# A change to a kernel

A Trainium2 kernel in raw Bass. Each change is traced through the code before it is run; then its result is given, and at the end why.

## The inputs

From the reference program:

~~~python
kernel_name = 'mk_macaron_d1_jaxref_r8_6c8691'
~~~

The reference program's inputs, by name, type and shape:

~~~text
L0_attn_x: float32 [2, 1024, 128]
L0_attn_Wq: float32 [128, 128]
L0_attn_Wk: float32 [128, 128]
L0_attn_Wv: float32 [128, 128]
L0_attn_Wo: float32 [128, 128]
L0_ffn_Wqkv: float32 [6, 128, 3072]
L0_ffn_q_scale: float32 [6, 64]
L0_ffn_k_scale: float32 [6, 64]
L0_ffn_Wo: float32 [6, 1024, 128]
L0_ffn_ln_g: float32 [6, 128]
L0_ffn_ln_b: float32 [6, 128]
L0_ffn_W1: float32 [6, 128, 682]
L0_ffn_b1: float32 [6, 682]
L0_ffn_W2: float32 [6, 341, 128]
L0_ffn_b2: float32 [6, 128]
~~~

## The kernel

This version passes the check below. Parts that the changes do not touch are left out, as marked.

~~~python
from contextlib import ExitStack
import numpy as np
import concourse.bass as bass
from concourse import mybir
FP32 = mybir.dt.float32
BF16 = mybir.dt.bfloat16
INT32 = mybir.dt.int32
ALU = mybir.AluOpType
ACT = mybir.ActivationFunctionType
AX_X = mybir.AxisListType.X
P = 128
BATCH, SEQ, DIM = 2, 1024, 128
DEPTH, HEADS, DHEAD = 6, 16, 64
WINDOW = 32
INNER = HEADS * DHEAD
FF = int(DIM * 4 * 2 / 3)
FFB = [P, P, FF - 2 * P]
TILES = BATCH * SEQ // P
PAIRS = TILES // 2
TPB = SEQ // P
PADDED = WINDOW + SEQ
KEYS = 64 + WINDOW
QUAD = 4 * KEYS
BODIES = DEPTH * PAIRS
# ... lines 25 to 48 stand in the diff
def known(eng, value):
    return value if isinstance(value, int) else eng.snap(value)
def pair_column(n):
    p = n % PAIRS
    return p * (2 * P) + p // (PAIRS // 2) * WINDOW + WINDOW
# ... lines 54 to 60 left out
def spread(ap, shape):
    return ap.unsqueeze(2).broadcast_to(shape)
class Rsqrt:
# ... lines 64 to 67 left out
    def step(self):
        e, k = self.eng, self.k
        if k:
            e.wait_ge(self.done, self.count + k)
        if k == 0:
            i = e.tensor_scalar(self.xc, self.x, 1e-24, None, ALU.max)
        elif k == 1:
            i = e.tensor_scalar(self.y.bitcast(INT32), self.xc.bitcast(INT32), -0.5, RSQRT_MAGIC, ALU.mult, ALU.add)
        elif k % 3 == 2:
            i = e.scalar_tensor_tensor(self.a, self.y, -0.5, self.y, ALU.mult, ALU.mult)
        elif k % 3 == 0:
            i = e.tensor_tensor(self.b, self.a, self.xc, ALU.mult)
        else:
            i = e.scalar_tensor_tensor(self.y, self.b, 1.5, self.y, ALU.add, ALU.mult)
        i.then_inc(self.done, 1)
        self.k += 1
    def rest(self):
        while self.k < STEPS:
            self.step()
def layernorm_to_columns(nc, base, xT, ident, psum, name):
    with ExitStack() as ctx:
        sb = lambda n, s: ctx.enter_context(nc.sbuf_tensor(f"{name}_{n}", s, FP32))
        sem = lambda n: ctx.enter_context(nc.semaphore(f"{name}_{n}"))
        centred, square = sb("centred", [P, TILES, DIM]), sb("square", [P, TILES, DIM])
        mean, var, varc = sb("mean", [P, TILES]), sb("var", [P, TILES]), sb("varc", [P, TILES])
        rstd, ta, tb = sb("rstd", [P, TILES]), sb("ta", [P, TILES]), sb("tb", [P, TILES])
        stats, newton, normed, turned, evacuated = (sem(x) for x in ("stats", "newton", "normed", "turned", "evacuated"))
        block = ctx.enter_context(nc.Block())
        @block.vector
        def _(dve):
            full = [P, TILES, DIM]
# ... lines 99 to 126 left out
def add_half_of_columns(nc, base, xT, ident, psum, name):
    with ExitStack() as ctx:
        sem = lambda n: ctx.enter_context(nc.semaphore(f"{name}_{n}"))
# ... lines 130 to 144 left out
def stack(nc, dram, const, xT, psum, name):
# ... lines 146 to 148 left out
    with ctx:
        def sb(n, shape, dt=FP32):
            return ctx.enter_context(nc.sbuf_tensor(f"{name}_{n}", shape, dt))
        def sem(n):
            return ctx.enter_context(nc.semaphore(f"{name}_{n}"))
        w_qkv = sb("w_qkv", [P, 3 * INNER])
        w_o = sb("w_o", [P, INNER // P, DIM])
        w_1 = sb("w_1", [P, 2 * FF])
        w_2 = sb("w_2", [P, 3, DIM])
        ffn_cols = sb("ffn_cols", [P, 9])
        qk_scales = sb("qk_scales", [P, 4 * DHEAD])
        x1T = sb("x1T", [P, BATCH * PADDED])
# ... lines 161 to 170 stand in the diff
        qT = sb("qT", [P, 8, P])
        kT = sb("kT", [P, 2, 8, 2, WINDOW + P])
        v_tok = sb("v_tok", [P, 2, INNER])
        v_win = sb("v_win", [KEYS, 2, 2, INNER])
        top = sb("top", [P, HEADS])
        shifted = sb("shifted", [P, 4, QUAD])
        probs = sb("probs", [P, 4, QUAD])
        total, rtotal = sb("total", [P, HEADS]), sb("rtotal", [P, HEADS])
        probs_n = sb("probs_n", [P, 4, QUAD])
        pT = sb("pT", [KEYS, 4, 4 * P])
        oT = sb("oT", [P, 8, 2 * P])
# ... lines 182 to 188 stand in the diff
        xnT = sb("xnT", [P, 2 * P])
        up = sb("up", [P, 3, 2 * P])
        gate = sb("gate", [P, 3, 2 * P])
        hidden = sb("hidden", [P, 3, 2 * P])
        y2 = sb("y2", [P, 2 * P])
        proj_full, s_full, tr_full = sem("proj_full"), sem("s_full"), sem("tr_full")
        tr_evac, v_evac, squared, exp_done = sem("tr_evac"), sem("v_evac"), sem("squared"), sem("exp_done")
        zeroed = sem("zeroed")
# ... lines 197 to 219 stand in the diff
                sp.dma_start(w_1[:], dram["W1"][bass.ds(l, 1), :, :].rearrange("o p n -> p (o n)")).then_inc(ffn_loaded, 16)
                sp.dma_start(w_2[:, 0:2, :], dram["W2"][bass.ds(l, 1), 0:2 * P, :].rearrange("o (j p) n -> p (o j) n", p=P)).then_inc(ffn_loaded, 16)
                sp.dma_start(w_2[0:FFB[2], 2, :], dram["W2"][bass.ds(l, 1), 2 * P:FF, :].rearrange("o p n -> p (o n)")).then_inc(ffn_loaded, 16)
                sp.dma_start(ffn_cols[:], dram["ffn_cols"][bass.ds(l, 1), :, :].rearrange("o p n -> p (o n)")).then_inc(ffn_loaded, 16)
            def move_v(n, s):
                wait(sp, v_evac, 2 * (2 * n + s) + 2)
                now, before = v_tok[:, s, :], v_tok[:, 1 - s, :]
# ... lines 227 to 252 left out
            with sp.Fori(1, DEPTH - 1) as l:
                layer(l, False, False)
            layer(DEPTH - 1, False, True)
        @block.tensor
        def _(pe):
            def project(i, c):
# ... lines 259 to 270 stand in the diff
            def scores(n, s, q):
                i = 2 * n + s
                wait(pe, s_sub, 4 * i + q - 1)
                if q == 0:
                    pe.wait_ge(tr_evac, job(n, "AB"[s] + "KT0") + 1)
                    wait(pe, kprev_done, i)
# ... lines 277 to 286 left out
                last.then_inc(s_full, 1)
            def tenant(n, name):
                wait(pe, tr_evac, job(n, name) - 2)
                return psum[:, bank_of(n, name), :]
# ... lines 291 to 332 stand in the diff
                last.then_inc(tr_full, 1)
            def ffn_columns(n):
                bank = tenant(n, "B*XN")
                pe.wait_ge(xn_done, n)
                for t in range(2):
                    last = nc.tensor.transpose(bank[:, t * P:(t + 1) * P], xn_tok[:, t, :], ident[:])
                last.then_inc(tr_full, 1)
            def ffn_up(n, j):
                bank = tenant(n, f"B*H{j}")
                if j == 0:
                    pe.wait_ge(tr_evac, job(n, "B*XN") + 1)
                    pe.wait_ge(ffn_loaded, (n - 1) // PAIRS * 64 + 64)
                m = FFB[j]
                nc.tensor.matmul(bank[0:m, 0:2 * P], w_1[:, j * P:j * P + m], xnT[:], start=True, stop=True, skip_group_check=True)
                nc.tensor.matmul(bank[0:m, 2 * P:4 * P], w_1[:, FF + j * P:FF + j * P + m], xnT[:],
                                 start=True, stop=True, skip_group_check=True).then_inc(tr_full, 1)
            def ffn_down(n):
                bank = tenant(n, "B*FO")
                pe.wait_ge(hidden_done, 3 * n)
                for j, m in enumerate(FFB):
                    last = nc.tensor.matmul(bank[:, 0:2 * P], w_2[0:m, j, :], hidden[0:m, j, :], start=(j == 0), stop=(j == 2))
                last.then_inc(tr_full, 1)
            def turn(n):
                first = isinstance(n, int) and n == 0
# ... lines 357 to 404 stand in the diff
                ffn_up(BODIES, j)
            ffn_down(BODIES)
        @block.scalar
        def _(act):
            def evac(n, name):
                act.wait_ge(tr_full, job(n, name) + 1)
                return psum[:, bank_of(n, name), :]
            def evac_q(n, s, half):
                bank = evac(n, "AB"[s] + f"QT{half}")
                wait(act, s_full, 4 * (2 * n + s))
                nc.scalar.activation(qT[:, 4 * half:4 * half + 4, :], bank.rearrange("p (j t) -> p j t", j=4),
                                     ACT.Copy).then_inc(tr_evac, 1)
            def evac_k(n, s, half):
                bank = evac(n, "AB"[s] + f"KT{half}").rearrange("p (j t) -> p j t", j=4)
                act.wait_ge(zeroed, 2)
                for h2 in range(2):
                    r = slice(64 * h2, 64 * h2 + 64)
# ... lines 422 to 452 stand in the diff
                act.wait_ge(ffn_loaded, (n - 1) // PAIRS * 64 + 64)
                nc.scalar.activation(xnT[:], bank[:, 0:2 * P], ACT.Identity, bias=ffn_cols[:, 1:2], scale=ffn_cols[:, 0:1]).then_inc(tr_evac, 1)
            def evac_up(n, j):
                m = FFB[j]
                bank = evac(n, f"B*H{j}")
                wait(act, hidden_done, 3 * (n - 1))
                nc.scalar.activation(gate[0:m, j, :], bank[0:m, 2 * P:4 * P], ACT.Gelu, bias=ffn_cols[0:m, 5 + j:6 + j])
                nc.scalar.activation(up[0:m, j, :], bank[0:m, 0:2 * P], ACT.Identity, bias=ffn_cols[0:m, 2 + j:3 + j]).then_inc(tr_evac, 1)
            def evac_down(n):
                bank = evac(n, "B*FO")
                wait(act, x2_done, n - 1)
                nc.scalar.activation(y2[:], bank[:, 0:2 * P], ACT.Identity, bias=ffn_cols[:, 8:9]).then_inc(tr_evac, 1)
            def turn(n):
                first = isinstance(n, int) and n == 0
# ... lines 467 to 505 stand in the diff
                evac_up(BODIES, j)
            evac_down(BODIES)
        @block.vector
        def _(dve):
# ... lines 510 to 513 left out
            def top_of(n, s, q):
                dve.wait_ge(s_full, 4 * (2 * n + s) + q + 1)
                dve.tensor_reduce(top[:, 4 * q:4 * q + 4], heads4(s_bank(q)), AX_X, ALU.max).then_inc(max_done, 1)
            def subtract_top(n, s, q):
                i = 2 * n + s
                dve.wait_ge(max_done, 4 * i + q + 1)
# ... lines 520 to 534 stand in the diff
                if c == 0:
                    dve.wait_ge(tables_done, i + 1)
                wait(dve, qk_normed, 4 * (i - 1) + c + 1)
                straight_c = straight[:, c, :].rearrange("p (h d) -> p h d", d=DHEAD)
                crossed_c = crossed[:, c, :].rearrange("p (h d) -> p h d", d=DHEAD)
                hd = DHEAD // 2
                dve.tensor_tensor(straight_c, bank, cos.unsqueeze(1).broadcast_to([P, 8, DHEAD]), ALU.mult)
                for lo, hi in ((0, hd), (hd, 0)):
                    x = dve.tensor_tensor(crossed_c[:, :, lo:lo + hd], bank[:, :, hi:hi + hd],
                                          sin[:, lo:lo + hd].unsqueeze(1).broadcast_to([P, 8, hd]), ALU.mult)
                x.then_inc(rotary_done, 1)
                wait(dve, newton, STEPS * i)
                dve.tensor_reduce(norm2[:, 8 * c:8 * c + 8], squares[:, c, :].rearrange("p (h d) -> p h d", d=DHEAD),
                                  AX_X, ALU.add).then_inc(norm2_done, 1)
# ... lines 549 to 555 stand in the diff
                dve.tensor_scalar(kT[:, 1 - s, :, :, 0:WINDOW].rearrange("p j h t -> p (j h) t"),
# ... lines 557 to 584 stand in the diff
                dve.tensor_tensor(hidden[0:m, j, :], up[0:m, j, :], gate[0:m, j, :], ALU.mult).then_inc(hidden_done, 1)
            def ffn_residual(n):
                c = pair_column(n - 1)
                dve.wait_ge(tr_evac, job(n, "B*FO") + 1)
                dve.tensor_tensor(xT[:, bass.ds(c, 2 * P)], y2[:], x1T[:, bass.ds(c, 2 * P)], ALU.add).then_inc(x2_done, 1)
            def turn(n):
                first = isinstance(n, int) and n == 0
# ... lines 592 to 636 stand in the diff
            dve.memset(norm2[:], 1.0).then_inc(zeroed, 1)
            dve.memset(x1T[:], 0.0).then_inc(zeroed, 1)
            dve.wait_ge(zeroed, 4)
            shift(0, 0)
# ... lines 641 to 653 stand in the diff
        @block.gpsimd
        def _(pool):
            def fold(i, n, s):
                pool.wait_ge(scales_loaded, i // TILES * 16 + 16)
                wait(pool, norm2_done, 4 * (i - 1))
                at = (n % (TPB // 2) * 2 + s) * (4 * DHEAD)
                pool.tensor_tensor(turn_tables[:, s, :], tables[:, bass.ds(at, 4 * DHEAD)], qk_scales[:], ALU.mult).then_inc(tables_done, 1)
            def normalise(n, s, q):
# ... lines 662 to 668 stand in the diff
                pool.wait_ge(rotary_done, 4 * i + c + 1)
                pool.tensor_tensor(straight[:, c, :], straight[:, c, :], crossed[:, c, :], ALU.add).then_inc(qk_added, 1)
            def scale(i, c, turned):
                if c == 0:
                    pool.wait_ge(newton, STEPS * i + STEPS)
                    pool.wait_ge(qk_added, 4 * i + 4)
                wait(pool, tr_full, turned)
                pool.tensor_tensor(qk[:, c, :].rearrange("p (h d) -> p h d", d=DHEAD),
                                   straight[:, c, :].rearrange("p (h d) -> p h d", d=DHEAD),
                                   spread(rnorm[:, 8 * c:8 * c + 8], [P, 8, DHEAD]), ALU.mult).then_inc(qk_normed, 1)
            def turn(n):
                last = isinstance(n, int) and n == BODIES - 1
                for s in range(2):
                    more = not (last and s == 1)
# ... lines 683 to 695 stand in the diff
            for c in range(4):
                scale(0, c, 0)
            over_turns(pool, turn)
def window_attention(nc, dram, const, base, xT, psum):
    ident, ident16, masks = const["ident"], const["ident16"], const["masks"]
    HD = DIM // HEADS
    BLOCKS = 2 * TILES
    ctx = ExitStack()
    with ctx:
        def sb(n, shape, dt=FP32):
            return ctx.enter_context(nc.sbuf_tensor(f"wa_{n}", shape, dt))
        def sem(n):
            return ctx.enter_context(nc.semaphore(f"wa_{n}"))
# ... lines 709 to 712 left out
        v_win = sb("v_win", [KEYS, BLOCKS, DIM])
# ... lines 714 to 723 left out
        oT = sb("oT", [P, P])
        loaded, kv_full, kv_evac, q_spread = sem("loaded"), sem("kv_full"), sem("kv_evac"), sem("q_spread")
        s_full, max_done, s_sub, exp_done = sem("s_full"), sem("max_done"), sem("s_sub"), sem("exp_done")
        sum_done, rec_done, probs_normed = sem("sum_done"), sem("rec_done"), sem("probs_normed")
# ... lines 728 to 739 left out
        def _(pe):
# ... lines 741 to 766 left out
            def turn_probs(t, q):
                wait(pe, p_evac, 4 * t + q - 1)
                pe.wait_ge(probs_normed, 4 * t + q + 1)
                for h in range(4):
                    last = nc.tensor.transpose(psum[0:KEYS, 2 + q % 2, h * P:(h + 1) * P], probs_n[:, q, h * KEYS:(h + 1) * KEYS], ident[:])
                last.then_inc(p_turned, 1)
# ... lines 773 to 801 left out
        def _(act):
# ... lines 803 to 812 left out
            def exps(t, q):
                act.wait_ge(s_sub, 4 * t + q + 1)
                wait(act, probs_normed, 4 * (t - 1) + q + 1)
                nc.scalar.activation(probs[:, q, :], shifted[:, q, :], ACT.Exp).then_inc(exp_done, 1)
            def evac_p(t, q):
                act.wait_ge(p_turned, 4 * t + q + 1)
                nc.scalar.activation(pT[:, q, :], psum[0:KEYS, 2 + q % 2, :], ACT.Copy).then_inc(p_evac, 1)
# ... lines 820 to 836 left out
        def _(dve):
# ... lines 838 to 845 left out
            def sums(t, q):
                dve.wait_ge(exp_done, 4 * t + q + 1)
                dve.tensor_reduce(total[:, 4 * q:4 * q + 4], heads4(probs[:, q, :]), AX_X, ALU.add).then_inc(sum_done, 1)
                dve.wait_ge(sum_done, 4 * t + q + 1)
                wait(dve, probs_normed, 4 * (t - 1) + q + 1)
                dve.reciprocal(rtotal[:, 4 * q:4 * q + 4], total[:, 4 * q:4 * q + 4]).then_inc(rec_done, 1)
# ... lines 852 to 867 left out
        def _(pool):
# ... lines 869 to 876 left out
            def normalise(t, q):
                pool.wait_ge(rec_done, 4 * t + q + 1)
                wait(pool, p_turned, 4 * (t - 1) + q + 1)
                pool.tensor_tensor(heads4(probs_n[:, q, :]), heads4(probs[:, q, :]),
                                   spread(rtotal[:, 4 * q:4 * q + 4], [P, 4, KEYS]), ALU.mult).then_inc(probs_normed, 1)
# ... lines 882 to 895 left out
def macaron(nc, dram, out):
    ctx = ExitStack()
    with ctx:
        def sb(n, shape, dt=FP32):
            return ctx.enter_context(nc.sbuf_tensor(n, shape, dt))
# ... lines 901 to 907 left out
        psum = ctx.enter_context(nc.psum_tensor("psum", [P, 8, 512], FP32))
# ... lines 909 to 937 left out
def rotary_constants():
    f = np.float32
    half = np.arange(0, DHEAD, 2, dtype=f)
# ... lines 941 to 960 left out
def kernel(L0_attn_x, L0_attn_Wq, L0_attn_Wk, L0_attn_Wv, L0_attn_Wo, L0_ffn_Wqkv, L0_ffn_q_scale,
# ... lines 962 to 973 left out
    for part in range(2):
# ... lines 975 to 988 left out
    dram = {n: nc.dram_tensor(f"in_{n}", v.shape, mybir.dt.from_np(v.dtype), kind="ExternalInput").ap() for n, v in arrays.items()}
# ... lines 990 to 993 left out
~~~

## The check

Each version is built for the chip and then run in the instruction-level simulator with its race detector on. The run must end, and the outputs must be finite and agree with the reference within bounds. A version can fail by a data race, a semaphore race, a deadlock, NaN or inf, wrong values, a read of memory that it has not written, or a refusal by the build. The simulator fills memory that was never written with NaN and refuses most reads of bytes that still belong to an earlier tile. The race detector takes semaphore waits and drains, with what follows from them, as order. Queue order serves between TensorE's matmuls and transposes, except in the row-tile case below; on another engine it does not order a compute instruction's write after an earlier compute instruction's read, whatever the distance. It also counts as data races, when nothing orders them, two engines on one PSUM bank and 32-partition quadrant, reads included; two matmuls from different row tiles of one tiling mode into one bank and quadrant; and two Pool instructions in which different Q7 cores both read or both write the same 16 partitions, the cores being counted from each operand's start partition. A wait on an engine's compute instruction covers its earlier compute instructions. Most reads of SBUF or PSUM bytes last written under another tensor's name are refused, padding included.

## Change 1, to the kernel above

~~~diff
--- before.py
+++ after.py
@@ -25,24 +25,27 @@
 MASKED = -1.0e30
 RSQRT_MAGIC = float(0x5F3759DF)
 STEPS = 11
-CHUNKS = ["v0", "v1", "q0", "k0", "q1", "k1"]
-TURN_A = ["QT0", "KT0", "QT1", "KT1", "*XT", "PT0", "PT1", "OT0", "PT2", "PT3", "OT1"]
-TURN_B = ["QT0", "KT0", "QT1", "KT1", "*XN", "*H0", "*H1", "*H2", "PT0", "PT1", "OT0", "PT2", "PT3",
-          "OT1", "*FO", "WO"]
+CHUNKS = ["q0", "k0", "q1", "k1", "v0", "v1"]
+TURN_A = ["QT0", "KT0", "QT1", "KT1", "*PT0", "*PT1", "*PT2", "*OT0", "*PT3", "*OT1", "*WO"]
+TURN_B = ["QT0", "KT0", "QT1", "KT1", "*XT", "PT0", "PT1", "PT2", "OT0", "*XN", "PT3", "*H0", "*H1", "*H2",
+          "OT1", "*FO"]
 TURN = ["A" + x for x in TURN_A] + ["B" + x for x in TURN_B]
 FIRST_TURN = [x for x in TURN if "*" not in x]
+REST = ["A*PT0", "A*PT1", "A*PT2", "A*OT0", "A*PT3", "A*OT1", "A*WO", "B*XT", "B*XN", "B*H0", "B*H1", "B*H2", "B*FO"]
 SKIPPED = len(TURN) - len(FIRST_TURN)
 def job(n, name):
     if isinstance(n, int) and n == 0:
         return FIRST_TURN.index(name)
     if isinstance(n, int) and n == BODIES:
-        return len(TURN) * BODIES - SKIPPED + ["A*XT", "B*XN", "B*H0", "B*H1", "B*H2", "B*FO"].index(name)
+        return len(TURN) * BODIES - SKIPPED + REST.index(name)
     return n * len(TURN) + (TURN.index(name) - SKIPPED)
 def bank_of(n, name):
     if isinstance(n, int):
         return 5 + job(n, name) % 3
     return 5 + (TURN.index(name) - SKIPPED) % 3
-assert len(TURN) % 3 == 0 and SKIPPED % 3 == 0
+assert len(TURN) % 3 == 0
+def of_tile_before(s, name):
+    return "B" + name if s else "A*" + name
 def wait(eng, sem, value):
     if not (isinstance(value, int) and value <= 0):
         eng.wait_ge(sem, value)
@@ -161,10 +164,10 @@
         xs = sb("xs", [P, 2, P])
         turn_tables = sb("turn_tables", [P, 2, 4 * DHEAD])
         squares = sb("squares", [P, 4, 512])
-        norm2 = sb("norm2", [P, 2 * HEADS + 2])
-        norm2c = sb("norm2c", [P, 2 * HEADS + 2])
-        rnorm = sb("rnorm", [P, 2 * HEADS + 2])
-        na, nb = sb("na", [P, 2 * HEADS + 2]), sb("nb", [P, 2 * HEADS + 2])
+        norm2 = sb("norm2", [P, 2 * HEADS])
+        norm2c = sb("norm2c", [P, 2 * HEADS])
+        rnorm = sb("rnorm", [P, 2 * HEADS])
+        na, nb = sb("na", [P, 2 * HEADS]), sb("nb", [P, 2 * HEADS])
         straight = sb("straight", [P, 4, 512])
         crossed = sb("crossed", [P, 4, 512])
         qk = sb("qk", [P, 4, 512])
@@ -182,7 +185,7 @@
         y1 = sb("y1", [P, 2 * P])
         xs2 = sb("xs2", [P, 2 * P])
         x_tok = sb("x_tok", [P, 2, P])
-        lmean = sb("lmean", [P, 2])
+        lmean, lvar, lvarc, rstd, la, lb = (sb(x, [P, 2]) for x in ("lmean", "lvar", "lvarc", "rstd", "la", "lb"))
         xc_tok = sb("xc_tok", [P, 2, P])
         lsq = sb("lsq", [P, 2, P])
         xn_tok = sb("xn_tok", [P, 2, P])
@@ -197,23 +200,25 @@
         xs_done, max_done, s_sub, sum_done, rec_done = (sem(x) for x in ("xs_done", "max_done", "s_sub", "sum_done", "rec_done"))
         rotary_done, norm2_done, newton = sem("rotary_done"), sem("norm2_done"), sem("newton")
         kprev_done, x1_done, xs2_done, ln_done, xn_done = (sem(x) for x in ("kprev_done", "x1_done", "xs2_done", "ln_done", "xn_done"))
-        hidden_done, x2_done = sem("hidden_done"), sem("x2_done")
+        hidden_done, x2_done, ln_newton = sem("hidden_done"), sem("x2_done"), sem("ln_newton")
         tables_done, probs_normed, qk_added, qk_normed = (sem(x) for x in ("tables_done", "probs_normed", "qk_added", "qk_normed"))
         qkv_loaded, scales_loaded, wo_loaded, ffn_loaded, v_moved = (sem(x) for x in ("qkv_loaded", "scales_loaded", "wo_loaded", "ffn_loaded", "v_moved"))
         block = ctx.enter_context(nc.Block())
+        LOADS = [16, 32, None, None, 48, None]
         def s_bank(q):
             return psum[:, 3 + q % 2, 0:QUAD]
         @block.sync
         def _(sp):
             def load_qkv(l):
-                folded, l = known(sp, TILES * l), known(sp, l)
-                wait(sp, proj_full, known(sp, 6 * TILES * l))
-                sp.dma_start(w_qkv[:], dram["Wqkv"][bass.ds(l, 1), :, :].rearrange("o p n -> p (o n)")).then_inc(qkv_loaded, 16)
-                wait(sp, tables_done, folded)
+                for part, chunks_done in enumerate((3, 4, 6)):
+                    at = slice(part * INNER, (part + 1) * INNER)
+                    wait(sp, proj_full, known(sp, 6 * TILES * l - 6 + chunks_done) if not isinstance(l, int) or l else 0)
+                    sp.dma_start(w_qkv[:, at], dram["Wqkv"][bass.ds(l, 1), :, at].rearrange("o p n -> p (o n)")).then_inc(qkv_loaded, 16)
+                wait(sp, tables_done, TILES * l)
                 sp.dma_start(qk_scales[:], dram["qk_scales"][bass.ds(l, 1), :, :].rearrange("o p n -> p (o n)")).then_inc(scales_loaded, 16)
             def load_wo(l):
                 if not (isinstance(l, int) and l == 0):
-                    wait(sp, tr_full, known(sp, job(PAIRS * l - 1, "BWO") + 1))
+                    wait(sp, tr_full, known(sp, job(PAIRS * l, "A*WO") + 1))
                 sp.dma_start(w_o[:], dram["Wo"][bass.ds(l, 1), :, :].rearrange("o (j p) n -> p (o j) n", p=P)).then_inc(wo_loaded, 16)
             def load_ffn(l):
                 wait(sp, x2_done, known(sp, PAIRS * l))
@@ -259,12 +264,14 @@
                 if c == 0:
                     pe.wait_ge(xs_done, i + 1)
                 at = {"v": 2 * INNER, "q": 0, "k": INNER}[CHUNKS[c][0]] + 512 * int(CHUNKS[c][1])
-                if c < 3:
-                    wait(pe, norm2_done, 4 * (i - 1) + 2 + c)
-                elif c < 5:
-                    wait(pe, v_evac, 2 * i + c - 2)
+                if c == 0:
+                    wait(pe, norm2_done, 4 * i)
+                elif c < 3:
+                    wait(pe, v_evac, 2 * (i - 1) + c)
                 else:
-                    wait(pe, norm2_done, 4 * i + 1)
+                    wait(pe, norm2_done, 4 * i + c - 2)
+                if LOADS[c] is not None:
+                    pe.wait_ge(qkv_loaded, i // TILES * 48 + LOADS[c])
                 par = 0 if isinstance(i, int) and i == 0 else project.parity
                 nc.tensor.matmul(psum[:, c % 3, :], xs[:, par, :], w_qkv[:, at:at + 512],
                                  start=True, stop=True).then_inc(proj_full, 1)
@@ -291,42 +298,41 @@
             def turn_qk(n, s, what, half):
                 name = "AB"[s] + what + str(half)
                 bank = tenant(n, name)
-                c = CHUNKS.index(what[0].lower() + str(half)) - 2
+                c = CHUNKS.index(what[0].lower() + str(half))
                 pe.wait_ge(qk_normed, 4 * (2 * n + s) + c + 1)
                 for j in range(4):
                     last = nc.tensor.transpose(bank[:, j * P:(j + 1) * P], qk[:, c, j * P:(j + 1) * P], ident[:])
                 last.then_inc(tr_full, 1)
             def turn_probs(n, s, q):
-                bank = tenant(n, "AB"[s] + f"PT{q}")
-                pe.wait_ge(probs_normed, 4 * (2 * n + s) + q + 1)
+                bank = tenant(n, of_tile_before(s, f"PT{q}"))
+                pe.wait_ge(probs_normed, 4 * (2 * n + s - 1) + q + 1)
                 for h in range(4):
                     last = nc.tensor.transpose(bank[0:KEYS, h * P:(h + 1) * P], probs_n[:, q, h * KEYS:(h + 1) * KEYS], ident[:])
                 last.then_inc(tr_full, 1)
             def times_v(n, s, half):
-                name = "AB"[s] + f"OT{half}"
-                bank = tenant(n, name)
-                pe.wait_ge(tr_evac, job(n, "AB"[s] + f"PT{2 * half + 1}") + 1)
+                bank = tenant(n, of_tile_before(s, f"OT{half}"))
+                pe.wait_ge(tr_evac, job(n, of_tile_before(s, f"PT{2 * half + 1}")) + 1)
                 if half == 0:
-                    pe.wait_ge(v_moved, 48 * (2 * n + s) + 48)
+                    pe.wait_ge(v_moved, 48 * (2 * n + s))
                 for pr in range(4):
                     for b in range(2):
                         for h2 in range(2):
                             h = 8 * half + 2 * pr + h2
                             last = nc.tensor.matmul(
                                 bank[64 * h2:64 * h2 + 64, pr * P + 64 * b:pr * P + 64 * b + 64],
-                                v_win[:, s, b, h * DHEAD:(h + 1) * DHEAD],
+                                v_win[:, 1 - s, b, h * DHEAD:(h + 1) * DHEAD],
                                 pT[:, h // 4, h % 4 * P + 64 * b:h % 4 * P + 64 * b + 64],
                                 start=True, stop=True, skip_group_check=True)
                 last.then_inc(tr_full, 1)
             def times_wo(n):
-                bank = tenant(n, "BWO")
-                pe.wait_ge(tr_evac, job(n, "BOT1") + 1)
-                pe.wait_ge(wo_loaded, n // PAIRS * 16 + 16)
+                bank = tenant(n, "A*WO")
+                pe.wait_ge(tr_evac, job(n, "A*OT1") + 1)
+                pe.wait_ge(wo_loaded, (n - 1) // PAIRS * 16 + 16)
                 for j in range(8):
                     last = nc.tensor.matmul(bank[:, 0:2 * P], w_o[:, j, :], oT[:, j, :], start=(j == 0), stop=(j == 7))
                 last.then_inc(tr_full, 1)
             def ffn_tokens(n):
-                bank = tenant(n, "A*XT")
+                bank = tenant(n, "B*XT")
                 pe.wait_ge(xs2_done, n)
                 for t in range(2):
                     last = nc.tensor.transpose(bank[:, t * P:(t + 1) * P], xs2[:, t * P:(t + 1) * P], ident[:])
@@ -357,48 +363,60 @@
                 last = isinstance(n, int) and n == BODIES - 1
                 for s in range(2):
                     more = not (last and s == 1)
+                    before = not (first and s == 0)
+                    ffn = not first and s == 1
                     i1 = 2 * n + s + 1
                     project.parity = 1 - s
                     for half in range(2):
                         turn_qk(n, s, "QT", half)
                         turn_qk(n, s, "KT", half)
-                    if not first:
-                        (ffn_columns if s else ffn_tokens)(n)
+                    if more:
+                        project(i1, 0)
                     scores(n, s, 0)
+                    if ffn:
+                        ffn_tokens(n)
+                    if more:
+                        project(i1, 1)
                     scores(n, s, 1)
-                    if more:
-                        if s == 1:
-                            pe.wait_ge(qkv_loaded, (n + 1) // PAIRS * 16 + 16)
-                        project(i1, 0)
-                        project(i1, 1)
+                    if before:
+                        turn_probs(n, s, 0)
+                        turn_probs(n, s, 1)
+                    if more:
+                        project(i1, 2)
                     scores(n, s, 2)
-                    if more:
-                        project(i1, 2)
+                    if before:
+                        turn_probs(n, s, 2)
+                    if more:
+                        project(i1, 3)
                     scores(n, s, 3)
-                    if more:
-                        project(i1, 3)
-                    if s and not first:
-                        ffn_up(n, 0)
+                    if before:
+                        times_v(n, s, 0)
+                    if ffn:
+                        ffn_columns(n)
+                    if before:
+                        turn_probs(n, s, 3)
                     if more:
                         project(i1, 4)
-                    if s and not first:
-                        ffn_up(n, 1)
+                    if ffn:
+                        for j in range(3):
+                            ffn_up(n, j)
+                    if before:
+                        times_v(n, s, 1)
                     if more:
                         project(i1, 5)
-                    if s and not first:
-                        ffn_up(n, 2)
-                    for half in range(2):
-                        turn_probs(n, s, 2 * half)
-                        turn_probs(n, s, 2 * half + 1)
-                        times_v(n, s, half)
-                    if s:
-                        if not first:
-                            ffn_down(n)
+                    if ffn:
+                        ffn_down(n)
+                    if s == 0 and not first:
                         times_wo(n)
-            pe.wait_ge(qkv_loaded, 16)
             for c in range(6):
                 project(0, c)
             over_turns(pe, turn)
+            for q in (0, 1, 2):
+                turn_probs(BODIES, 0, q)
+            times_v(BODIES, 0, 0)
+            turn_probs(BODIES, 0, 3)
+            times_v(BODIES, 0, 1)
+            times_wo(BODIES)
             ffn_tokens(BODIES)
             ffn_columns(BODIES)
             for j in range(3):
@@ -422,31 +440,31 @@
                     last = nc.scalar.activation(kT[r, s, 4 * half:4 * half + 4, h2, WINDOW:], bank[r], ACT.Copy)
                 last.then_inc(tr_evac, 1)
             def evac_v(i, par, c):
+                act.wait_ge(proj_full, 6 * i + 5 + c)
+                wait(act, v_moved, 48 * i)
+                nc.scalar.activation(v_tok[:, par, 512 * c:512 * c + 512], psum[:, 1 + c, :], ACT.Copy).then_inc(v_evac, 1)
+            def square(i, c):
                 act.wait_ge(proj_full, 6 * i + c + 1)
-                wait(act, v_moved, 48 * i)
-                nc.scalar.activation(v_tok[:, par, 512 * c:512 * c + 512], psum[:, c, :], ACT.Copy).then_inc(v_evac, 1)
-            def square(i, c):
-                act.wait_ge(proj_full, 6 * i + c + 3)
                 wait(act, norm2_done, 4 * (i - 1) + c + 1)
-                nc.scalar.activation(squares[:, c, :], psum[:, (c + 2) % 3, :], ACT.Square).then_inc(squared, 1)
+                nc.scalar.activation(squares[:, c, :], psum[:, c % 3, :], ACT.Square).then_inc(squared, 1)
             def exps(n, s, q):
                 i = 2 * n + s
                 act.wait_ge(s_sub, 4 * i + q + 1)
                 wait(act, probs_normed, 4 * (i - 1) + q + 1)
                 nc.scalar.activation(probs[:, q, :], shifted[:, q, :], ACT.Exp, scale=8.0).then_inc(exp_done, 1)
             def evac_p(n, s, q):
-                bank = evac(n, "AB"[s] + f"PT{q}")
+                bank = evac(n, of_tile_before(s, f"PT{q}"))
                 nc.scalar.activation(pT[:, q, :], bank[0:KEYS, :], ACT.Copy).then_inc(tr_evac, 1)
             def evac_o(n, s, half):
-                bank = evac(n, "AB"[s] + f"OT{half}")
-                nc.scalar.activation(oT[:, 4 * half:4 * half + 4, s * P:(s + 1) * P], bank.rearrange("p (j t) -> p j t", j=4),
+                bank = evac(n, of_tile_before(s, f"OT{half}"))
+                nc.scalar.activation(oT[:, 4 * half:4 * half + 4, (1 - s) * P:(2 - s) * P], bank.rearrange("p (j t) -> p j t", j=4),
                                      ACT.Copy).then_inc(tr_evac, 1)
             def evac_wo(n):
-                bank = evac(n, "BWO")
-                wait(act, x1_done, n)
+                bank = evac(n, "A*WO")
+                wait(act, x1_done, n - 1)
                 nc.scalar.activation(y1[:], bank[:, 0:2 * P], ACT.Copy).then_inc(tr_evac, 1)
             def evac_ffn_tokens(n):
-                bank = evac(n, "A*XT")
+                bank = evac(n, "B*XT")
                 nc.scalar.activation(x_tok[:], bank[:, 0:2 * P].rearrange("p (t d) -> p t d", t=2), ACT.Copy).then_inc(tr_evac, 1)
             def evac_ffn_columns(n):
                 bank = evac(n, "B*XN")
@@ -467,39 +485,61 @@
                 last = isinstance(n, int) and n == BODIES - 1
                 for s in range(2):
                     more = not (last and s == 1)
+                    before = not (first and s == 0)
+                    ffn = not first and s == 1
                     i1 = 2 * n + s + 1
                     for half in range(2):
                         evac_q(n, s, half)
                         evac_k(n, s, half)
-                    if not first:
-                        (evac_ffn_columns if s else evac_ffn_tokens)(n)
+                    if more:
+                        square(i1, 0)
+                    if ffn:
+                        evac_ffn_tokens(n)
                     exps(n, s, 0)
+                    if more:
+                        square(i1, 1)
+                    if before:
+                        evac_p(n, s, 0)
+                        evac_p(n, s, 1)
                     exps(n, s, 1)
                     if more:
+                        square(i1, 2)
+                    if before:
+                        evac_p(n, s, 2)
+                    exps(n, s, 2)
+                    if more:
+                        square(i1, 3)
+                    exps(n, s, 3)
+                    if before:
+                        evac_o(n, s, 0)
+                    if ffn:
+                        evac_ffn_columns(n)
+                    if before:
+                        evac_p(n, s, 3)
+                    if more:
                         evac_v(i1, 1 - s, 0)
+                    if ffn:
+                        for j in range(3):
+                            evac_up(n, j)
+                    if before:
+                        evac_o(n, s, 1)
+                    if more:
                         evac_v(i1, 1 - s, 1)
-                    exps(n, s, 2)
-                    if more:
-                        square(i1, 0)
-                    exps(n, s, 3)
-                    for c in range(3):
-                        if more:
-                            square(i1, c + 1)
-                        if s and not first:
-                            evac_up(n, c)
-                    for half in range(2):
-                        evac_p(n, s, 2 * half)
-                        evac_p(n, s, 2 * half + 1)
-                        evac_o(n, s, half)
-                    if s:
-                        if not first:
-                            evac_down(n)
+                    if ffn:
+                        evac_down(n)
+                    if s == 0 and not first:
                         evac_wo(n)
+            for c in range(4):
+                square(0, c)
             evac_v(0, 0, 0)
             evac_v(0, 0, 1)
-            for c in range(4):
-                square(0, c)
             over_turns(act, turn)
+            for q in (0, 1, 2):
+                evac_p(BODIES, 0, q)
+            evac_o(BODIES, 0, 0)
+            evac_p(BODIES, 0, 3)
+            evac_o(BODIES, 0, 1)
+            evac_wo(BODIES)
             evac_ffn_tokens(BODIES)
             evac_ffn_columns(BODIES)
             for j in range(3):
@@ -520,15 +560,17 @@
                 wait(dve, exp_done, 4 * (i - 1) + q + 1)
                 dve.tensor_tensor(heads4(shifted[:, q, :]), heads4(s_bank(q)), spread(top[:, 4 * q:4 * q + 4], [P, 4, KEYS]),
                                   ALU.subtract).then_inc(s_sub, 1)
-            def sums(n, s, q):
+            def sum_of(n, s, q):
                 i = 2 * n + s
                 dve.wait_ge(exp_done, 4 * i + q + 1)
                 dve.tensor_reduce(total[:, 4 * q:4 * q + 4], heads4(probs[:, q, :]), AX_X, ALU.add).then_inc(sum_done, 1)
+            def invert_sum(n, s, q):
+                i = 2 * n + s
                 dve.wait_ge(sum_done, 4 * i + q + 1)
                 wait(dve, probs_normed, 4 * (i - 1) + q + 1)
                 dve.reciprocal(rtotal[:, 4 * q:4 * q + 4], total[:, 4 * q:4 * q + 4]).then_inc(rec_done, 1)
             def rotate(i, par, c):
-                bank = psum[:, (c + 2) % 3, :].rearrange("p (h d) -> p h d", d=DHEAD)
+                bank = psum[:, c % 3, :].rearrange("p (h d) -> p h d", d=DHEAD)
                 t = turn_tables[:, par, :].rearrange("p (f d) -> p f d", f=4)
                 cos, sin = t[:, 2 * (c % 2), :], t[:, 2 * (c % 2) + 1, :]
                 dve.wait_ge(squared, 4 * i + c + 1)
@@ -549,7 +591,7 @@
             def norms(i):
                 dve.wait_ge(norm2_done, 4 * i + 4)
                 wait(dve, qk_normed, 4 * i)
-                Rsqrt(dve, newton, STEPS * i, norm2[:], norm2c[:], rnorm[:], na[:], nb[:]).rest()
+                return Rsqrt(dve, newton, STEPS * i, norm2[:], norm2c[:], rnorm[:], na[:], nb[:])
             def previous_keys(n, s):
                 dve.wait_ge(tr_evac, job(n, "AB"[s] + "KT1") + 1)
                 keep = 1.0 if s == 0 else inside[:, bass.ds((n + 1) % (TPB // 2), 1)]
@@ -557,28 +599,35 @@
                                   kT[:, s, :, :, P:P + WINDOW].rearrange("p j h t -> p (j h) t"), keep, None, ALU.mult).then_inc(kprev_done, 1)
             def attention_residual(n):
                 c = pair_column(n - 1)
-                dve.wait_ge(tr_evac, job(n - 1, "BWO") + 1)
+                dve.wait_ge(tr_evac, job(n, "A*WO") + 1)
                 dve.tensor_tensor(x1T[:, bass.ds(c, 2 * P)], y1[:], xT[:, bass.ds(c, 2 * P)], ALU.add).then_inc(x1_done, 1)
                 dve.wait_ge(x1_done, n)
                 dve.tensor_scalar(xs2[0:64, :], x1T[0:64, bass.ds(c, 2 * P)], 1.0, None, ALU.mult)
                 dve.tensor_scalar(xs2[64:P, :], x1T[64:P, bass.ds(c - 1, 2 * P)], 1.0, None, ALU.mult).then_inc(xs2_done, 1)
-            def layernorm_stats(n):
+            def layernorm(n, step):
                 full = [P, 2, P]
-                dve.wait_ge(tr_evac, job(n, "A*XT") + 1)
-                dve.tensor_reduce(lmean[:], x_tok[:], AX_X, ALU.add).then_inc(ln_done, 1)
-                dve.wait_ge(ln_done, 6 * (n - 1) + 1)
-                dve.tensor_scalar(lmean[:], lmean[:], -1.0 / DIM, None, ALU.mult).then_inc(ln_done, 1)
-                dve.wait_ge(ln_done, 6 * (n - 1) + 2)
-                dve.tensor_tensor(xc_tok[:], x_tok[:], spread(lmean[:], full), ALU.add).then_inc(ln_done, 1)
-                dve.wait_ge(ln_done, 6 * (n - 1) + 3)
-                dve.tensor_tensor(lsq[:], xc_tok[:], xc_tok[:], ALU.mult).then_inc(ln_done, 1)
-                dve.wait_ge(ln_done, 6 * (n - 1) + 4)
-                dve.tensor_reduce(norm2[:, 2 * HEADS:], lsq[:], AX_X, ALU.add).then_inc(ln_done, 1)
-                dve.wait_ge(ln_done, 6 * (n - 1) + 5)
-                dve.tensor_scalar(norm2[:, 2 * HEADS:], norm2[:, 2 * HEADS:], 1.0 / DIM, 1e-5, ALU.mult, ALU.add).then_inc(ln_done, 1)
-            def layernorm_apply(n, i):
-                dve.wait_ge(newton, STEPS * i + STEPS)
-                dve.tensor_tensor(xn_tok[:], xc_tok[:], spread(rnorm[:, 2 * HEADS:], [P, 2, P]), ALU.mult).then_inc(xn_done, 1)
+                if step == 0:
+                    dve.wait_ge(tr_evac, job(n, "B*XT") + 1)
+                    x = dve.tensor_reduce(lmean[:], x_tok[:], AX_X, ALU.add)
+                else:
+                    dve.wait_ge(ln_done, 6 * (n - 1) + step)
+                if step == 1:
+                    x = dve.tensor_scalar(lmean[:], lmean[:], -1.0 / DIM, None, ALU.mult)
+                if step == 2:
+                    x = dve.tensor_tensor(xc_tok[:], x_tok[:], spread(lmean[:], full), ALU.add)
+                if step == 3:
+                    x = dve.tensor_tensor(lsq[:], xc_tok[:], xc_tok[:], ALU.mult)
+                if step == 4:
+                    x = dve.tensor_reduce(lvar[:], lsq[:], AX_X, ALU.add)
+                if step == 5:
+                    x = dve.tensor_scalar(lvar[:], lvar[:], 1.0 / DIM, 1e-5, ALU.mult, ALU.add)
+                x.then_inc(ln_done, 1)
+            def layernorm_rsqrt(n):
+                dve.wait_ge(ln_done, 6 * n)
+                return Rsqrt(dve, ln_newton, STEPS * (n - 1), lvar[:], lvarc[:], rstd[:], la[:], lb[:])
+            def layernorm_apply(n):
+                dve.wait_ge(ln_newton, STEPS * n)
+                dve.tensor_tensor(xn_tok[:], xc_tok[:], spread(rstd[:], [P, 2, P]), ALU.mult).then_inc(xn_done, 1)
             def gated(n, j):
                 m = FFB[j]
                 dve.wait_ge(tr_evac, job(n, f"B*H{j}") + 1)
@@ -592,45 +641,98 @@
                 last = isinstance(n, int) and n == BODIES - 1
                 for s in range(2):
                     more = not (last and s == 1)
+                    ffn = not first and s == 1
                     i1 = 2 * n + s + 1
-                    ffn = not first
-                    if ffn and s == 0:
+                    if ffn:
                         attention_residual(n)
-                    for q in range(2):
-                        top_of(n, s, q)
-                        subtract_top(n, s, q)
-                    if ffn and s == 0:
-                        layernorm_stats(n)
+                    top_of(n, s, 0)
+                    subtract_top(n, s, 0)
+                    if more:
+                        rotate(i1, 1 - s, 0)
+                    if ffn:
+                        layernorm(n, 0)
+                    top_of(n, s, 1)
+                    if ffn:
+                        layernorm(n, 1)
+                    subtract_top(n, s, 1)
+                    if ffn:
+                        layernorm(n, 2)
+                    if more:
+                        rotate(i1, 1 - s, 1)
+                    if ffn:
+                        layernorm(n, 3)
+                    sum_of(n, s, 0)
+                    if ffn:
+                        layernorm(n, 4)
                     top_of(n, s, 2)
+                    if ffn:
+                        layernorm(n, 5)
                     subtract_top(n, s, 2)
-                    sums(n, s, 0)
-                    if more:
-                        rotate(i1, 1 - s, 0)
+                    root = layernorm_rsqrt(n) if ffn else None
+                    invert_sum(n, s, 0)
+                    if ffn:
+                        root.step()
+                    if more:
+                        rotate(i1, 1 - s, 2)
+                    if ffn:
+                        root.step()
                     top_of(n, s, 3)
+                    if ffn:
+                        root.step()
                     subtract_top(n, s, 3)
-                    sums(n, s, 1)
-                    if more:
-                        rotate(i1, 1 - s, 1)
-                    sums(n, s, 2)
-                    if more:
-                        rotate(i1, 1 - s, 2)
-                    sums(n, s, 3)
-                    if ffn and s == 1:
-                        gated(n, 0)
+                    if ffn:
+                        root.step()
+                    sum_of(n, s, 1)
+                    if ffn:
+                        root.step()
+                    invert_sum(n, s, 1)
                     if more:
                         rotate(i1, 1 - s, 3)
+                    roots = norms(i1) if more else None
+                    if more:
+                        roots.step()
+                    sum_of(n, s, 2)
+                    if more:
+                        roots.step()
+                    if ffn:
+                        root.step()
+                    invert_sum(n, s, 2)
+                    if more:
+                        roots.step()
+                    if ffn:
+                        root.step()
+                    sum_of(n, s, 3)
+                    if more:
+                        roots.step()
+                    if ffn:
+                        root.step()
+                    invert_sum(n, s, 3)
+                    if more:
+                        roots.step()
+                    if ffn:
+                        root.step()
+                    if more:
                         previous_keys(n, s)
-                    if ffn and s == 1:
-                        gated(n, 1)
-                    if more:
-                        norms(i1)
-                    if ffn and s == 0:
-                        layernorm_apply(n, i1)
-                    if ffn and s == 1:
-                        gated(n, 2)
+                        roots.step()
+                    if ffn:
+                        root.step()
+                    if more:
+                        roots.step()
+                    if ffn:
+                        root.step()
+                    if more:
+                        roots.step()
+                    if ffn:
+                        layernorm_apply(n)
+                    if more:
+                        roots.step()
                     if not last:
                         shift(n + 1, s)
-                    if ffn and s == 1:
+                    if more:
+                        roots.rest()
+                    if ffn:
+                        for j in range(3):
+                            gated(n, j)
                         ffn_residual(n)
             dve.memset(kT[:], 0.0).then_inc(zeroed, 1)
             dve.memset(v_tok[:], 0.0).then_inc(zeroed, 1)
@@ -641,13 +743,13 @@
             shift(0, 1)
             for c in range(4):
                 rotate(0, 0, c)
-            norms(0)
+            norms(0).rest()
             over_turns(dve, turn)
             attention_residual(BODIES)
-            layernorm_stats(BODIES)
-            dve.wait_ge(ln_done, 6 * BODIES)
-            Rsqrt(dve, newton, STEPS * 2 * BODIES, norm2[:], norm2c[:], rnorm[:], na[:], nb[:]).rest()
-            layernorm_apply(BODIES, 2 * BODIES)
+            for step in range(6):
+                layernorm(BODIES, step)
+            layernorm_rsqrt(BODIES).rest()
+            layernorm_apply(BODIES)
             for j in range(3):
                 gated(BODIES, j)
             ffn_residual(BODIES)
@@ -662,7 +764,7 @@
                 i = 2 * n + s
                 pool.wait_ge(rec_done, 4 * i + q + 1)
                 if not (isinstance(i, int) and i == 0):
-                    wait(pool, tr_full, (job(n, f"APT{q}") if s else job(n - 1, f"BPT{q}")) + 1)
+                    pool.wait_ge(tr_full, job(n, of_tile_before(s, f"PT{q}")) + 1)
                 pool.tensor_tensor(heads4(probs_n[:, q, :]), heads4(probs[:, q, :]),
                                    spread(rtotal[:, 4 * q:4 * q + 4], [P, 4, KEYS]), ALU.mult).then_inc(probs_normed, 1)
             def add(i, c):
@@ -683,13 +785,15 @@
                     i1 = 2 * n + s + 1
                     if more:
                         fold(i1, n + s, 1 - s)
-                    for q in range(4):
-                        normalise(n, s, q)
+                    for q in range(3):
                         if more:
                             add(i1, q)
-                    if more:
+                        normalise(n, s, q)
+                    if more:
+                        add(i1, 3)
                         for c in range(4):
                             scale(i1, c, job(n, "AB"[s] + "KT1") + 1)
+                    normalise(n, s, 3)
             fold(0, 0, 0)
             for c in range(4):
                 add(0, c)
~~~

### Trace

1. Inventory, in diff order.
- Job tables: `CHUNKS`, `TURN_A`, `TURN_B`, `REST`, `job`, `of_tile_before`; transpose banks 5-7.
- SBUF: `norm2` family shrinks to 32 columns; `lvar`, `lvarc`, `rstd`, `la`, `lb` are new.
- Semaphores: `ln_newton`, and `LOADS` thresholds on `qkv_loaded`.
- SP: `load_qkv` becomes three DMAs; `load_wo` waits on `A*WO`.
- PE: `project` waits and order; `turn_probs`, `times_v`, `times_wo` lag one tile.
- ACT: `evac_v`, `square` banks; lagged evacuations.
- DVE: split sums, stepped layernorm and Rsqrt, new order.
- Pool: adds before normalises, scales before `normalise(n, s, 3)`.

2. Job numbers. `TURN` has 11+16=27 names, `FIRST_TURN` 4+10=14, `SKIPPED`=13, and `REST` has 13. Turn 0 uses jobs 0..13; turn 1 starts at 27-13=14; the tail starts at 27*48-13=1283. The symbolic bank for index 0 is 5+(-13)%3=7, and job 14 gives 5+14%3=7. They agree.

3. Do PE and ACT walk the same list? PE at s=1: four QK, XT, PT0, PT1, PT2, OT0, XN, PT3, H0-2, OT1, FO. ACT evacuates in exactly that order, and both match `TURN_B`. At s=0: PT0-2, OT0, PT3, OT1, WO on both. The tail follows `REST`. `tenant` waits for job-3 to be evacuated, which is the previous user of the bank.

4. Projection banks, `c % 3`.
- c=0 follows k1 of tile i-1 in bank 0: `wait(pe, norm2_done, 4 * i)` covers its four rotates.
- c=1,2 follow v0,v1: `v_evac` 2(i-1)+1 and +2.
- c=3,4,5 follow c=0,1,2: `norm2_done` 4i+1, +2, +3.
- `evac_v` reads bank 1+c after `proj_full` 6i+5+c. These close.

5. `v_win`. `times_v(n,s)` reads slot 1-s for tile i-1 after `v_moved` 48*i. Could move of tile i1 overwrite slot 1-s while OT1 of tile i1-2 still reads it? `move_v` waits for `v_evac` 2*i1+2. That increment comes from the second `evac_v`, placed after `evac_o(n, s, 1)`, which has waited for OT1. Closed even without the omitted lines. `v_tok` closes through `wait(act, v_moved, 48 * i)`.

6. `pT` and `oT`. ACT rewrites `pT` only after a new PT job's `tr_full`, behind the earlier OT matmuls; the Trainium skill says matmuls start and complete in program order. For pair n-1, `oT[..., 0:P]` comes from turn n-1 at s=1 and `oT[..., P:2P]` from turn n at s=0, then `times_wo(n)` waits for job A*OT1+1. The next write awaits OT0 in B, a later job than WO.

7. `probs_n`. Pool waits for `tr_full` at this turn's PTq, which transposes tile i-1's probabilities, before writing tile i's. PE's PTq waits for `probs_normed` 4(i-1)+q+1. This is not a cycle: each PTq needs only the previous tile's normalise. `normalise(…,3)` sits after `scale`, needing `newton` for i1, whose DVE steps need only rotates and old scales.

8. Layernorm. Steps give `ln_done` 6(n-1)+1..6n, each waited by the next. `layernorm_rsqrt` waits 6n; `ln_newton` runs from 11(n-1) to 11n, and apply waits 11n. At s=1 the steps number 5 before `invert_sum(1)`, then 6 more before `layernorm_apply`: after `sum_of(2)`, `invert_sum(2)`, `sum_of(3)`, `invert_sum(3)`, `previous_keys`, and the following `more` step. That totals 11. On the last turn `more` is false, yet the same `root.step()` lines run. All new names are written before they are read.

9. `load_wo` now waits for A*WO in turn 8l. That job follows ACT's `evac_v` for tile 16l+1, which needs tile 16l's move, so SP's position matters. The order inside `layer` is left out, so nothing is decided from it.

10. Weight regions in `load_qkv`. Last-tile chunks are q0,k0,q1,k1,v0,v1. The Q part is rewritten after 3 chunks, K after 4, V after 6. For l=1 the thresholds are 93, 94, 96. No weight is overwritten while still read.

11. Now the arrival side. Each of the three DMAs has `.then_inc(qkv_loaded, 16)`. PE has `pe.wait_ge(qkv_loaded, i // TILES * 48 + LOADS[c])`, giving 16 for q0, 32 for k0, 48 for v0. Is the first 16 necessarily the Q part's? At l=0, the threshold passed is 0, so `wait` emits nothing, and SP issues parts 0, 1 and 2 with no completion wait between them. All three may be in flight on one semaphore.

12. The Trainium skill's DMA page says each DMA's increments come from up to 16 engines finishing independently, that completion is not FIFO per issuing engine, and that two in-flight DMAs sharing a semaphore can satisfy an intermediate wait early. So 16 can consist of, say, 12 from part 0 and 4 from part 1. Then `project(0, 0)` may read unfinished columns 0:512.

13. Does another line order them? For l=0 `xs_done` is a DVE product and says nothing about weights. The old single `pe.wait_ge(qkv_loaded, 16)` faced one DMA, hence a full count; it is removed. For l=1, part 1 needs only `proj_full` 94 and part 2 only 96; neither follows from part 0 landing. PE's wait for 64 at tile 16 can therefore also mix increments. The value 80 has the same defect. Only 48 and 96, the totals, are sound.

14. Contrast with `ffn_loaded`: four DMAs, but the wait is for 64, the full batch. `v_moved` is likewise awaited in 48s, with the next batch held back by `v_evac`. The new thresholds are the only partial counts printed here.

15. Forecast: bank rotation, job numbering and the lagged attention stages close. The split load leaves waits at 16 and 32 that increments of different DMAs can meet, from the very first projection. The semaphore race is met at that wait, ahead of any data consequence in `w_qkv`. A pass would need the checker to treat DMAs of one SP queue as completing in order.

Verdict before the run: it fails with a semaphore race (chance of passing: 14 in 100).

### Result

The version failed with a semaphore race.

~~~text
SemaphoreRace: PE (I-480) waits for semaphore $135 f1_qkv_loaded >= 16, which can be met by SP (I-160) (incremented it to 16) and also by SP (I-162) (incremented it to 48): on hardware the wait may pass after either.
~~~

## Trying a fix

Steps 11 to 13 found this fault: PE I-480 is `project(0, 0)` waiting for 16 on `f1_qkv_loaded`, while SP I-160 and I-162, from the split load, raise it to 16 and 48 unordered. Each weight part needs its own semaphore, awaited at full count.

~~~diff
--- before.py
+++ after.py
@@ -202,8 +202,9 @@
         kprev_done, x1_done, xs2_done, ln_done, xn_done = (sem(x) for x in ("kprev_done", "x1_done", "xs2_done", "ln_done", "xn_done"))
         hidden_done, x2_done, ln_newton = sem("hidden_done"), sem("x2_done"), sem("ln_newton")
+        k_loaded, v_loaded = sem("k_loaded"), sem("v_loaded")
         tables_done, probs_normed, qk_added, qk_normed = (sem(x) for x in ("tables_done", "probs_normed", "qk_added", "qk_normed"))
         qkv_loaded, scales_loaded, wo_loaded, ffn_loaded, v_moved = (sem(x) for x in ("qkv_loaded", "scales_loaded", "wo_loaded", "ffn_loaded", "v_moved"))
         block = ctx.enter_context(nc.Block())
-        LOADS = [16, 32, None, None, 48, None]
+        LOADS = [qkv_loaded, k_loaded, None, None, v_loaded, None]
         def s_bank(q):
             return psum[:, 3 + q % 2, 0:QUAD]
@@ -211,8 +212,8 @@
         def _(sp):
             def load_qkv(l):
-                for part, chunks_done in enumerate((3, 4, 6)):
+                for part, (chunks_done, loaded) in enumerate(((3, qkv_loaded), (4, k_loaded), (6, v_loaded))):
                     at = slice(part * INNER, (part + 1) * INNER)
                     wait(sp, proj_full, known(sp, 6 * TILES * l - 6 + chunks_done) if not isinstance(l, int) or l else 0)
-                    sp.dma_start(w_qkv[:, at], dram["Wqkv"][bass.ds(l, 1), :, at].rearrange("o p n -> p (o n)")).then_inc(qkv_loaded, 16)
+                    sp.dma_start(w_qkv[:, at], dram["Wqkv"][bass.ds(l, 1), :, at].rearrange("o p n -> p (o n)")).then_inc(loaded, 16)
                 wait(sp, tables_done, TILES * l)
                 sp.dma_start(qk_scales[:], dram["qk_scales"][bass.ds(l, 1), :, :].rearrange("o p n -> p (o n)")).then_inc(scales_loaded, 16)
@@ -272,5 +273,5 @@
                     wait(pe, norm2_done, 4 * i + c - 2)
                 if LOADS[c] is not None:
-                    pe.wait_ge(qkv_loaded, i // TILES * 48 + LOADS[c])
+                    pe.wait_ge(LOADS[c], i // TILES * 16 + 16)
                 par = 0 if isinstance(i, int) and i == 0 else project.parity
                 nc.tensor.matmul(psum[:, c % 3, :], xs[:, par, :], w_qkv[:, at:at + 512],
~~~

Each semaphore now counts one DMA per layer. The next layer's DMA on it waits for `proj_full` beyond the chunk that made the last wait on that part, so no uncounted increment can meet a wait. Two semaphores per stack are added, which should fit in the 256 on the core, of which some are reserved. The main risk is a hidden deadlock: `load_wo` now waits for `A*WO` in turn 8l, and its place in `layer` is left out. A pass remains more likely than not. Chance of passing: 66 in 100.

The patched version passed the check.

The pass confirms that one semaphore per weight part, awaited at its full count, cures the fault; it was not run on a chip. The forecast's "needs its own semaphore" holds only if q0 is not to wait for all three parts; one shared semaphore awaited at the layer's total would also be sound. The three-part load and the early reloads stay, no order is added, and the price is two more semaphores per stack. The deadlock that the forecast feared over `load_wo` rested on the left-out order inside `layer` and did not occur. The printed code shows no other partial count to mend.

## Why change 1 failed

The deciding rule is in the Trainium skill's DMA page: only the full count says that all of a DMA's data has landed, so a wait meant for one of several DMAs in flight together cannot rest on a count that they share, unless it takes the whole total. Before the change one `w_qkv` DMA per layer was awaited at its full 16.

A chip could be harmed: the skill page reports stale data on trn2 from a shared semaphore, so PE could multiply with unlanded `w_qkv` columns. This kernel on a chip: not run.

The trace in hindsight. The forecast was right, by the true cause, and steps 11 to 13 decided it. Recounted, these hold: 93, 94 and 96 for l=1, 64 and 80 at tile 16, 1283 for the tail's first job, and 11 root steps.

Step 9 met the left-out order inside `layer` and decided nothing from it. The patched version keeps the job tables, bank rotation and lagged stages, so its pass agrees with steps 2 to 8 for the simulator. In step 7, "need only rotates and old scales" is too narrow: in DVE's queue the `newton` steps for i1 also stand behind `sum_of`, `invert_sum` and `previous_keys`. The printed waits of these three do not need tile i's `normalise(n, s, 3)`, so they close no cycle through it. No second fault showed.

To carry over. When one DMA is split into several on one semaphore, check every wait whose threshold is below the batch total. Such a wait is sound if every increment that it does not count is ordered after the wait, or after the increments that it counts. Otherwise each part needs its own semaphore or the wait must take the whole total.
